# A change to a kernel

A Trainium2 kernel in raw Bass. Each change is traced through the code before it is run; then its result is given, and at the end why.

## The inputs

From the reference program:

~~~python
kernel_name = 'mk_xattn_ffn_d1_seqx_r8_db92a5'
~~~

The reference program's inputs, by name, type and shape:

~~~text
x: float32 [8, 128, 512]
ctx_4096: float32 [8, 128, 512]
L0_xattn_Wq: float32 [512, 4096]
L0_xattn_Wk: float32 [512, 512]
L0_xattn_Wv: float32 [512, 512]
L0_xattn_Wo: float32 [4096, 512]
L0_ffn_weight: float32 [512, 512]
L0_ffn_bias: float32 [512]
L0_ffn_gate_w: float32 [8, 512]
L0_ffn_in_channel_scale: float32 [8, 512]
L0_ffn_out_channel_scale: float32 [8, 512]
~~~

## The kernel

This version passes the check below. Parts that the changes do not touch are left out, as marked.

~~~python
import concourse.bass as bass
from concourse import mybir
from contextlib import ExitStack
HI, LO = 0, 1
TERMS = ((HI, HI), (HI, LO), (LO, HI))
def xattn_ffn(nc, x, ctx, wq, wk, wv, wo, ffn_w, ffn_b, gate_w, in_cs, out_cs, out):
    fp32 = mybir.dt.float32
    f32r = mybir.dt.float32r
    ALU = mybir.AluOpType
    ACT = mybir.ActivationFunctionType
    AX = mybir.AxisListType
    P = 128
    B, T, D = x.shape
    HC = D // P
    HEADS = wq.shape[1] // P
    G = wk.shape[1] // P
    QH = 4
    QUADS = HEADS // G // QH
    KEYS = 2 * T
    KC = KEYS // P
    E = gate_w.shape[0]
    HALF = 4
    NHALF = B // HALF
    UNITS = NHALF * QH
    PRE_UNITS = 2 * B + 2 * G * NHALF
    SCALE = float(P) ** -0.5
    EPS = 1e-5
    OS = 4
    LEAD = 3
    NB = KEYS // 32
    QB = P // 32
    es = ExitStack()
    with es:
        def sb(stack, name, shape, dt=fp32):
            return stack.enter_context(nc.sbuf_tensor(name, shape, dt))
        def sem(name):
            return es.enter_context(nc.semaphore(name))
        k_park = nc.dram_tensor("k_park", (G, P, B, 2, KEYS), fp32).ap()
        v_park = nc.dram_tensor("v_park", (G, P, B, 2, KC, P), fp32).ap()
        p_park = nc.dram_tensor("p_park", (4, QB, P, KC * QH * 32), fp32).ap()
        r_park = nc.dram_tensor("r_park", (4, P * QH), fp32).ap()
        xT = sb(es, "xT", [P, 2, HC, B * T], f32r)
        acc = sb(es, "acc", [P, B, D])
        wq_pair = sb(es, "wq_pair", [P, 2, HC, QH * P], f32r)
        raw_a = sb(es, "raw_a", [P, HC, D])
        raw_b = sb(es, "raw_b", [P, QH, D])
        ident = sb(es, "ident", [P, P])
# ... lines 48 to 54 left out
        rstd = sb(es, "rstd", [P, 2 * B])
        neg_half = sb(es, "neg_half", [P, 1])
        gate_raw = sb(es, "gate_raw", [P, D])
        scales = sb(es, "scales", [P, 2, D], f32r)
        nmax = sb(es, "nmax", [P, 2, 2])
        esum = sb(es, "esum", [P, 2, QH])
        rsum = sb(es, "rsum", [P, 2, QH])
        bias_b = sb(es, "bias_b", [P, D])
        gateT = sb(es, "gateT", [P, HC, E])
        with ExitStack() as pre:
            wv_pair = sb(pre, "wv_pair", [P, 2, HC, D], f32r)
            craw = sb(pre, "craw", [P, B, D])
            cT = sb(pre, "cT", [P, 2, HC, B * T], f32r)
# ... lines 68 to 70 left out
        with ExitStack() as att:
            kg = sb(att, "kg", [P, B, 2, KEYS], f32r)
            vg = sb(att, "vg", [P, B, 2, KC, P], f32r)
            qT = sb(att, "qT", [P, 2, QH, B * T], f32r)
            wo_pair = sb(att, "wo_pair", [P, 2, QH, D], f32r)
            prob = sb(att, "prob", [P, 2, 2, KEYS])
            p_turned = sb(att, "p_turned", [P, 2, NB, QH, 32])
            p_high = sb(att, "p_high", [P, QB, KC, QH * 32], f32r)
            r_all = sb(att, "r_all", [P, 2, P, QH])
            p_low = sb(att, "p_low", [P, 2, QB, KC, QH * 32], f32r)
            oT = sb(att, "oT", [P, 2, QH, T], f32r)
            gmin = sb(att, "gmin", [P, 1])
            gbias = sb(att, "gbias", [P, 1])
            gfac = sb(att, "gfac", [P, B])
            gexp = sb(att, "gexp", [P, E])
            gsum = sb(att, "gsum", [P, 1])
            grec = sb(att, "grec", [P, 1])
            route3 = sb(att, "route3", [P, P])
            routeT = sb(att, "routeT", [P, T], f32r)
        with ExitStack() as fin:
            yT = sb(fin, "yT", [P, 2, HC, T])
            oscale = sb(fin, "oscale", [P, OS, D])
        sgnT = wq_pair[:, HI]
        z_pair = wq_pair[:, LO].rearrange("p (n s) (c t) -> p n s c t", n=2, c=HC)
        bank = [es.enter_context(nc.psum_tensor(f"bank{i}", [P, 512], fp32)) for i in range(8)]
        s_bank, t_bank, proj_bank = bank[0:2], bank[2:4], bank[6:8]
        av_bank, wo_bank = bank[4], bank[5]
        router_bank = t_bank * (B // 2)
        oscale_bank = [proj_bank[0]] * B
        prod_bank = [proj_bank[1]] * (B - 3) + [wo_bank, s_bank[0]]
        last_prod = [s_bank[1], av_bank]
        x_in = [sem(f"x_in{b}") for b in range(B)]
        c_in = [sem(f"c_in{b}") for b in range(B)]
        wv_in = [sem(f"wv_in{c}") for c in range(HC)]
        wk_in, wq_in, wo_in, gate_in, bias_in, scales_in = (
# ... lines 106 to 112 left out
        zeroed, const_ready = sem("zeroed"), sem("const_ready")
# ... lines 114 to 121 left out
        proj_ready, proj_hi, proj_lo = sem("proj_ready"), sem("proj_hi"), sem("proj_lo")
        first_hi, first_lo = sem("first_hi"), sem("first_lo")
        s_ready, max_ready, exp_ready, turned, p_parked, p_in, r_parked, r_in = (
            [sem(f"{n}{p}") for p in range(2)]
            for n in ("s_ready", "max_ready", "exp_ready", "turned", "p_parked", "p_in", "r_parked",
                      "r_in"))
        rsum_ready, o_scaled = sem("rsum_ready"), sem("o_scaled")
        p_hi, p_lo, av_ready, o_hi, o_lo, wo_ready, wo_free, acc_ready = (
            sem(n) for n in ("p_hi", "p_lo", "av_ready", "o_hi", "o_lo", "wo_ready", "wo_free",
                             "acc_ready"))
        sgn_step, sgn_ready, sgnt_ready, sgnt_copied, gatet_ready, gatet_copied = (
            sem(n) for n in ("sgn_step", "sgn_ready", "sgnt_ready", "sgnt_copied", "gatet_ready",
                             "gatet_copied"))
        yt_ready, yt_copied, logit_ready, gmin_ready, gbias_ready, gexp_ready, route_ready = (
            sem(n) for n in ("yt_ready", "yt_copied", "logit_ready", "gmin_ready", "gbias_ready",
                             "gexp_ready", "route_ready"))
        gsum_ready, grec_ready, gfac_ready = (sem(n) for n in ("gsum_ready", "grec_ready", "gfac_ready"))
        routet_ready, routet_copied, iscale_ready, oscale_ready, oscale_copied = (
            sem(n) for n in ("routet_ready", "routet_copied", "iscale_ready", "oscale_ready",
                             "oscale_copied"))
# ... lines 142 to 147 left out
        def count(g, per_quad, qd, k):
            return g * (QUADS * per_quad) + (per_quad * qd + k)
        def quad_after(g, qd, k):
            return (g, qd + k) if qd + k < QUADS else (g + 1, qd + k - QUADS)
        def step_after(g, qd, t, k):
            return (g, qd, t + k) if t + k < B else (*quad_after(g, qd, 1), t + k - B)
        def pairs(g, qd, t):
            return g * (QUADS * B // 2) + (B // 2 * qd + t // 2 + 1)
        def head_cols(h):
            return slice(h * P, (h + 1) * P)
        def steps(g, qd, k):
            return g * (QUADS * B) + (B * qd + k + 1)
        def open_loop(engine, *semaphores):
            for s in semaphores:
                engine.sem_inc(s, 1)
        @block.sync
        def _(sp):
            wq_v = wq.rearrange("(c p) n -> p c n", p=P)
            wo_v = wo.rearrange("(h p) n -> p h n", p=P)
            def words(pair):
                return pair.bitcast(fp32)
            def load_x(b):
                sp.dma_start(acc[:, b, :], x[b]).then_inc(x_in[b], 16)
            def load_c(b):
                sp.dma_start(craw[:, b, :], ctx[b]).then_inc(c_in[b], 16)
            def load_wq(g, quad, c):
                cols = bass.ds(g * (QUADS * QH * P) + quad * QH * P, QH * P)
                sp.dma_start(raw_a[:, c, :], wq_v[:, c, cols]).then_inc(wq_in, 16)
            def load_wo(g, quad, h):
                head = bass.ds(g * (QUADS * QH) + quad * QH + h, 1)
                sp.dma_start(raw_b[:, h, :], wo_v[:, head, :].rearrange("p a n -> p (a n)")
                             ).then_inc(wo_in, 16)
            def load_k(g, b):
                sp.dma_start(words(kg[:, b, :, :]), k_park[g, :, b, :, :]).then_inc(k_in[b], 16)
            def load_v(g, b):
                sp.dma_start(words(vg[:, b, :, :, :]), v_park[g, :, b, :, :, :]).then_inc(v_in[b], 16)
# ... lines 184 to 239 left out
            def park_p(g, qd, t):
                for p in range(2):
                    sp.wait_ge(turned[p], steps(g, qd, t + 1))
                sp.dma_start(p_park[t % 4].rearrange("i (r j) e -> (i r) (j e)", j=QB),
                             p_turned[:, t % 2].rearrange("p k h q -> p (k h q)")
                             ).then_inc(p_parked[t % 2], 16)
                sp.wait_ge(rsum_ready, steps(g, qd, t + 1))
                sp.dma_start(r_park[t % 4].rearrange("(q h) -> q h", h=QH), rsum[:, t % 2]
                             ).then_inc(r_parked[t % 2], 16)
            def fetch_p(g, qd, t, first=False):
                sp.wait_ge(p_parked[t % 2], 16 * pairs(g, qd, t))
                if not first:
                    sp.wait_ge(av_ready, steps(g, qd, t - 1))
                sp.dma_start(words(p_low[:, t % 2]).rearrange("p i c q -> p i (c q)"),
                             p_park[t % 4].rearrange("i p e -> p i e")).then_inc(p_in[t % 2], 16)
            def fetch_r(g, qd, t, first=False):
                sp.wait_ge(r_parked[t % 2], 16 * pairs(g, qd, t))
                if not first:
                    sp.wait_ge(o_scaled, steps(g, qd, t - 2))
                sp.dma_start(r_all[:, t % 2].rearrange("p q h -> p (q h)"),
                             r_park[t % 4].rearrange("(a n) -> a n", a=1).broadcast_to((P, P * QH))
                             ).then_inc(r_in[t % 2], 16)
            park_p(0, 0, 0)
            fetch_p(0, 0, 0, first=True)
            fetch_r(0, 0, 0, first=True)
            park_p(0, 0, 1)
            fetch_p(0, 0, 1, first=True)
            def step(g, qd, t, last):
                final = last and qd == QUADS - 1
                first = g == 0 and qd == 0 and t == 0
                if not first and not (final and t + 1 >= B):
                    fetch_p(*step_after(g, qd, t, 1))
                if not (final and t + LEAD - 1 >= B):
                    park_p(*step_after(g, qd, t, LEAD - 1))
                if not (final and t + 1 >= B):
                    fetch_r(*step_after(g, qd, t, 1), first)
                if not final:
                    for h in {1: (0, 1), 5: (2,), 6: (3,)}.get(t, ()):
                        sp.wait_ge(wo_lo, count(g, QH, qd, QH))
                        load_wo(*quad_after(g, qd, 1), h)
                    ng, nqd = quad_after(g, qd, 1)
                    for c in {2: (0, 1), 3: (2,), 4: (3,)}.get(t, ()):
                        sp.wait_ge(wq_lo, count(ng, QH, nqd, QH))
                        if last:
                            sp.dma_start(raw_a[:, c, :], ffn_w[c * P:(c + 1) * P, :]).then_inc(ffn_in[c], 16)
                        else:
                            load_wq(*quad_after(g, qd, 2), c)
                if qd == QUADS - 1 and not last:
                    for p in range(2):
                        sp.wait_ge(s_ready[p], steps(g, qd, t + 1))
                    sp.wait_ge(av_ready, steps(g, qd, t + 1))
                    load_k(g + 1, t)
                    load_v(g + 1, t)
            def group(g, last):
                for qd in range(QUADS):
                    for t in range(B):
                        step(g, qd, t, last)
# ... lines 297 to 306 left out
        @block.gpsimd
        def _(pool):
            open_loop(pool, p_lo)
            pool.memset(ident[:, :], 0.0).then_inc(zeroed, 1)
            pool.memset(neg_half[:, :], -0.5).then_inc(const_ready, 1)
            pool.memset(scales[:, :, :].bitcast(fp32), 0.0).then_inc(zeroed, 1)
            pool.wait_ge(zeroed, 1)
            pool.affine_select(out=ident[:, :], in_=ident[:, :], compare_op=ALU.not_equal, fill=1.0,
                               base=0, pattern=[[-1, P]], channel_multiplier=1
                               ).then_inc(const_ready, 1)
            def split_lo(pair, raw, c, hi_sem, hi_count, lo_sem):
                pool.wait_ge(hi_sem, hi_count)
                nc.gpsimd.tensor_tensor(pair[:, LO, c, :], raw[:, c, :], pair[:, HI, c, :],
                                        ALU.subtract).then_inc(lo_sem, 1)
            def make_rstd(i):
                sign = 1.0 if i < B else -1.0
                col = slice(i, i + 1)
                pool.wait_ge(mv_ready, i + 1)
                nc.gpsimd.tensor_scalar(vare[:, col], mv[:, i, 1:2], EPS, None, ALU.add
                                        ).then_inc(rstd_step, 1)
                pool.wait_ge(rstd_step, 3 * i + 1)
                nc.gpsimd.tensor_tensor(rstd0[:, col], vare[:, col], neg_half[:, :], ALU.pow
                                        ).then_inc(rstd_step, 1)
                pool.wait_ge(rstd_step, 3 * i + 2)
                nc.gpsimd.tensor_scalar(nwt[:, col], rstd0[:, col], rstd0[:, col], vare[:, col],
                                        ALU.mult, ALU.mult).then_inc(rstd_step, 1)
                pool.wait_ge(rstd_step, 3 * i + 3)
                nc.gpsimd.tensor_scalar(nwt3[:, col], nwt[:, col], -0.5 * sign, 1.5 * sign, ALU.mult,
                                        ALU.add).then_inc(rstd_ready, 1)
                pool.wait_ge(rstd_ready, 2 * i + 1)
                nc.gpsimd.tensor_tensor(rstd[:, col], rstd0[:, col], nwt3[:, col], ALU.mult
                                        ).then_inc(rstd_ready, 1)
            pool.wait_ge(const_ready, 2)
            for b in range(B):
                make_rstd(b)
# ... lines 342 to 345 left out
            def bias_add(b):
                pool.wait_ge(y_ready, B + b + 1)
                nc.gpsimd.tensor_tensor(acc[:, b], acc[:, b], bias_b[:, :], ALU.add
                                        ).then_inc(bias_added, 1)
            def ffn_add(b):
                pool.wait_ge(scaled_ready, b + 1)
                pool.wait_ge(bias_added, b + 1)
                nc.gpsimd.tensor_tensor(acc[:, b], acc[:, b], oscale[:, b % OS], ALU.add
                                        ).then_inc(out_ready, 1)
            def p_rest(g, qd, t):
                pool.wait_ge(p_hi, steps(g, qd, t + 1))
                part = p_low[:, t % 2].rearrange("p i c q -> p (i c q)")
                nc.gpsimd.tensor_tensor(part, part.bitcast(fp32),
                                        p_high[:, :].rearrange("p i c q -> p (i c q)"),
                                        ALU.subtract).then_inc(p_lo, 1)
            def wq_rest(g, qd, h):
                cols = head_cols(h)
                pool.wait_ge(wq_hi, count(g, QH, qd, h + 1))
                nc.gpsimd.tensor_tensor(wq_pair[:, LO, :, cols], raw_a[:, :, cols],
                                        wq_pair[:, HI, :, cols], ALU.subtract).then_inc(wq_lo, 1)
            def wo_rest(g, qd, h):
                pool.wait_ge(wo_hi, count(g, QH, qd, h + 1))
                nc.gpsimd.tensor_tensor(wo_pair[:, LO, h, :], raw_b[:, h, :], wo_pair[:, HI, h, :],
                                        ALU.subtract).then_inc(wo_lo, 1)
# ... lines 370 to 383 left out
            def step(g, qd, t, last):
                if t == 0:
                    for h in range(QH):
                        wo_rest(g, qd, h)
                p_rest(*step_after(g, qd, t, 1))
                if t >= B - 3 and not last:
                    wq_rest(*quad_after(g, qd, 2), t - (B - 3))
                if t == 1 and not (last and qd == QUADS - 1):
                    wq_rest(*quad_after(g, qd, 1), 3)
                if last and qd == QUADS - 2 and 3 <= t < 3 + HC:
                    sgn(t - 3)
            def final_step(t):
                g, qd = G - 1, QUADS - 1
                if t + 1 < B:
                    p_rest(g, qd, t + 1)
                make_rstd(B + t - 1)
                if t >= 2:
                    bias_add(t - 2)
                if t >= 4:
                    ffn_add(t - 4)
            def group(g, last):
                for qd in range(QUADS):
                    for t in range(B):
                        if last and qd == QUADS - 1 and t > 0:
                            final_step(t)
                        else:
                            step(g, qd, t, last)
# ... lines 411 to 428 left out
        def _(act):
            open_loop(act, *exp_ready, p_hi, o_hi)
            def copy(dst, src):
                return nc.scalar.activation(dst, src, ACT.Copy)
            def split_hi(pair, raw, c, sem_):
                copy(pair[:, HI, c, :], raw[:, c, :]).then_inc(sem_, 1)
            def xt_half(b):
                act.wait_ge(xt_ready, b + 1)
                copy(xT[:, HI, :, b * T:(b + 1) * T],
                     t_bank[0][:, :].rearrange("p (c t) -> p c t", c=HC)).then_inc(xt_hi, 1)
            def ct_half(b):
                act.wait_ge(ct_ready, b + 1)
                copy(cT[:, HI, :, b * T:(b + 1) * T],
                     t_bank[1][:, :].rearrange("p (c t) -> p c t", c=HC)).then_inc(ct_hi, 1)
# ... lines 443 to 500 left out
            def exps(g, qd, t, p, first=False):
                act.wait_ge(max_ready[p], steps(g, qd, t + 1))
                act.wait_ge(turned[p], steps(g, qd, t))
                if not first:
                    act.wait_ge(rsum_ready, steps(g, qd, t - 1))
                for j in range(2):
                    h = 2 * p + j
                    ins = nc.scalar.activation(prob[:, p, j], s_bank[p][:, j * KEYS:(j + 1) * KEYS],
                                               ACT.Exp, bias=nmax[:, p, j:j + 1],
                                               accum_out=esum[:, t % 2, h:h + 1])
                ins.then_inc(exp_ready[p], 1)
            def p_half(g, qd, t, first=False):
                act.wait_ge(p_in[t % 2], 16 * pairs(g, qd, t))
                if not first:
                    act.wait_ge(av_ready, steps(g, qd, t))
                    act.wait_ge(p_lo, steps(g, qd, t))
                copy(p_high[:, :].rearrange("p i c q -> p (i c q)"),
                     p_low[:, t % 2].bitcast(fp32).rearrange("p i c q -> p (i c q)")).then_inc(p_hi, 1)
# ... lines 519 to 532 left out
            def o_half(g, qd, t):
                act.wait_ge(o_scaled, steps(g, qd, t))
                act.wait_ge(wo_ready, steps(g, qd, t))
                copy(oT[:, HI].rearrange("p h (i q) -> p h i q", i=QB),
                     av_bank[:, :].rearrange("p (i h q) -> p h i q", i=QB, h=QH)).then_inc(o_hi, 1)
            def sgn_copy(c):
                act.wait_ge(sgnt_ready, c + 1)
                copy(sgnT[:, c, :], proj_bank[c % 2][:, :]).then_inc(sgnt_copied, 1)
            def routet_copy(b):
                act.wait_ge(routet_ready, b + 1)
                act.wait_ge(oscale_ready, b)
                copy(routeT[:, :], router_bank[b][:, 0:T]).then_inc(routet_copied, 1)
            def oscale_copy(b):
                act.wait_ge(oscale_ready, b + 1)
                if b >= OS:
                    act.wait_ge(out_ready, b - OS + 1)
                act.wait_ge(gfac_ready, b + 1)
                nc.scalar.activation(oscale[:, b % OS], oscale_bank[b][:, :], ACT.Copy,
                                     scale=gfac[:, b:b + 1]).then_inc(oscale_copied, 1)
            def z_half(b):
                act.wait_ge(z_ready, b + 1)
                if b >= 2:
                    act.wait_ge(ffn_ready, b - 1)
                copy(z_pair[:, b % 2, HI], router_bank[b][:, :].rearrange("p (c t) -> p c t", c=HC)
                     ).then_inc(z_hi, 1)
            def yt_copy(b):
                act.wait_ge(yt_ready, b + 1)
                if b >= 2:
                    act.wait_ge(z_ready, b - 1)
                    act.wait_ge(logit_ready, b - 1)
                copy(yT[:, b % 2], router_bank[b][:, :].rearrange("p (c t) -> p c t", c=HC)
                     ).then_inc(yt_copied, 1)
            def gate_exp(b):
                act.wait_ge(gbias_ready, b + 1)
                if b >= 1:
                    act.wait_ge(gsum_ready, b)
                nc.scalar.activation(gexp[:, :], router_bank[b][:, 0:E], ACT.Exp, bias=gbias[:, :],
                                     scale=rstd[:, B + b:B + b + 1]).then_inc(gexp_ready, 1)
            def step(g, qd, t, last):
                final, ahead = last and qd == QUADS - 1, step_after(g, qd, t, LEAD)
                if t == 0:
                    wo_half(g, qd, 0)
                    wo_half(g, qd, 1)
                    wo_half(g, qd, 2)
                o_half(g, qd, t)
                if t == 0:
                    wo_half(g, qd, 3)
                exps(*ahead, 0)
                p_half(*step_after(g, qd, t, 1))
                if t >= B - 3 and not last:
                    wq_half(*quad_after(g, qd, 2), t - (B - 3))
                if t == 1 and not final:
                    wq_half(*quad_after(g, qd, 1), 3)
                if not final:
                    q_half(*quad_after(g, qd, 1), t)
                exps(*ahead, 1)
                if final:
                    sgn_copy(0)
                    sgn_copy(1)
            def ffn_norm(b):
                i = B + b
                if b == 0:
                    act.wait_ge(sgn_ready, HC)
                elif b >= 2:
                    act.wait_ge(yt_ready, b - 1)
                act.wait_ge(mv_ready, i + 1)
                nc.scalar.activation(y[:, i % 2], acc[:, b, :], ACT.Identity, bias=mv[:, i, 0:1],
                                     scale=-1.0).then_inc(y_ready, 1)
            def final_step(t):
                g, qd = G - 1, QUADS - 1
                if t >= 3:
                    z_half(t - 3)
                    oscale_copy(t - 3)
                ffn_norm(t - 1)
                o_half(g, qd, t)
                if t >= 2:
                    gate_exp(t - 2)
                if t + 1 < B:
                    p_half(g, qd, t + 1)
                if t + LEAD < B:
                    exps(g, qd, t + LEAD, 0)
                if t == 1:
                    sgn_copy(2)
                    sgn_copy(3)
                if t + LEAD < B:
                    exps(g, qd, t + LEAD, 1)
                if t >= 2:
                    routet_copy(t - 2)
                yt_copy(t - 1)
            def group(g, last):
                for qd in range(QUADS):
                    for t in range(B):
                        if last and qd == QUADS - 1 and t > 0:
                            final_step(t)
                        else:
                            step(g, qd, t, last)
# ... lines 629 to 652 left out
            routet_copy(B - 1)
            oscale_copy(B - 2)
            z_half(B - 1)
            oscale_copy(B - 1)
        @block.vector
        def _(dve):
            open_loop(dve, *max_ready, rsum_ready, *turned, o_lo, acc_ready)
            def subtract(dst, a, b):
                return nc.vector.tensor_tensor(dst, a, b, ALU.subtract)
            def layer_stats(i, b):
                nc.vector.bn_stats(stats[:, i % 2], acc[:, b, :]).then_inc(stats_ready, 1)
                dve.wait_ge(stats_ready, i + 1)
                nc.vector.bn_aggr(mv[:, i], stats[:, i % 2]).then_inc(mv_ready, 1)
            def layer_norm(i, b):
                dve.wait_ge(rstd_ready, 2 * i + 2)
                nc.vector.tensor_scalar(y[:, i % 2], acc[:, b, :], mv[:, i, 0:1], rstd[:, i:i + 1],
                                        ALU.subtract, ALU.mult).then_inc(y_ready, 1)
            def xt_rest(b):
                dve.wait_ge(xt_hi, b + 1)
                part = xT[:, :, :, b * T:(b + 1) * T]
                subtract(part[:, LO], t_bank[0][:, :].rearrange("p (c t) -> p c t", c=HC),
                         part[:, HI]).then_inc(xt_lo, 1)
            def ct_rest(b):
                dve.wait_ge(ct_hi, b + 1)
                part = cT[:, :, :, b * T:(b + 1) * T]
                subtract(part[:, LO], t_bank[1][:, :].rearrange("p (c t) -> p c t", c=HC),
                         part[:, HI]).then_inc(ct_lo, 1)
# ... lines 680 to 707 left out
            for u in range(G * NHALF):
                if u == 6:
                    dve.wait_ge(scales_hi, 3)
                    subtract(scales[32:32 + E], y[32:32 + E], scales[32:32 + E]).then_inc(scales_ready, 1)
                for kc in range(KC):
                    n = 2 * B + 2 * u + kc
# ... lines 714 to 717 left out
            def q_rest(g, qd, u, first=False):
                half, h = divmod(u, QH)
                done = 0
                if first and u == QH - 1:
                    done = T
                    dve.wait_ge(first_hi, 1)
                    nc.vector.scalar_tensor_tensor(qT[:, LO, h, 0:T], proj_bank[u % 2][:, 0:T], SCALE,
                                                   qT[:, HI, h, 0:T], ALU.mult, ALU.subtract
                                                   ).then_inc(first_lo, 1)
                dve.wait_ge(proj_hi, count(g, UNITS, qd, PRE_UNITS + u + 1))
                cols = slice(half * 512 + done, (half + 1) * 512)
                nc.vector.scalar_tensor_tensor(qT[:, LO, h, cols], proj_bank[u % 2][:, done:512], SCALE,
                                               qT[:, HI, h, cols], ALU.mult, ALU.subtract
                                               ).then_inc(proj_lo, 1)
            def row_max(g, qd, t, p):
                dve.wait_ge(s_ready[p], steps(g, qd, t + 1))
                nc.vector.tensor_reduce(nmax[:, p], s_bank[p][:, :].rearrange(
                    "p (h k) -> p h k", h=2), AX.X, ALU.max, negate=True).then_inc(max_ready[p], 1)
            def row_recip(g, qd, t, first=False):
                for p in range(2):
                    dve.wait_ge(exp_ready[p], steps(g, qd, t + 1))
                if not first:
                    dve.wait_ge(r_parked[t % 2], 16 * pairs(g, qd, t) - 16)
                nc.vector.reciprocal(rsum[:, t % 2], esum[:, t % 2]).then_inc(rsum_ready, 1)
            def turn(g, qd, t, p, first=False):
                dve.wait_ge(exp_ready[p], steps(g, qd, t + 1))
                if not first:
                    dve.wait_ge(p_parked[t % 2], 16 * pairs(g, qd, t) - 16)
                nc.vector.transpose(
                    p_turned[:, t % 2, :, 2 * p:2 * p + 2, :].rearrange("p k h q -> p h k q"),
                    prob[:, p].rearrange("p h (k e) -> p h k e", e=32)).then_inc(turned[p], 1)
            def accumulate(g, qd, t):
                dve.wait_ge(wo_ready, steps(g, qd, t + 1))
                nc.vector.tensor_tensor(acc[:, t], wo_bank[:, :], acc[:, t], ALU.add
                                        ).then_inc(acc_ready, 1)
            def o_scale(g, qd, t):
                dve.wait_ge(av_ready, steps(g, qd, t + 1))
                dve.wait_ge(r_in[t % 2], 16 * pairs(g, qd, t))
                o = av_bank[:, :].rearrange("p (i h q) -> p i h q", i=QB, h=QH)
                nc.vector.tensor_tensor(o, o, r_all[:, t % 2].rearrange("p (i q) h -> p i h q", i=QB),
                                        ALU.mult).then_inc(o_scaled, 1)
            def o_rest(g, qd, t):
                dve.wait_ge(o_hi, steps(g, qd, t + 1))
                subtract(oT[:, LO].rearrange("p h (i q) -> p h i q", i=QB),
                         av_bank[:, :].rearrange("p (i h q) -> p h i q", i=QB, h=QH),
                         oT[:, HI].rearrange("p h (i q) -> p h i q", i=QB)).then_inc(o_lo, 1)
            def ffn_stats(b):
                dve.wait_ge(acc_ready, steps(G - 1, QUADS - 1, b + 1))
                layer_stats(B + b, b)
            def z_make(b):
                dve.wait_ge(iscale_ready, b + 1)
                nc.vector.tensor_tensor(router_bank[b][:, :], router_bank[b][:, :],
                                        yT[:, b % 2].rearrange("p c t -> p (c t)"), ALU.mult
                                        ).then_inc(z_ready, 1)
            def z_rest(b):
                dve.wait_ge(z_hi, b + 1)
                subtract(z_pair[:, b % 2, LO],
                         router_bank[b][:, :].rearrange("p (c t) -> p c t", c=HC),
                         z_pair[:, b % 2, HI]).then_inc(z_lo, 1)
            def gate_max(b):
                dve.wait_ge(logit_ready, b + 1)
                nc.vector.tensor_reduce(gmin[:, :], router_bank[b][:, 0:E], AX.X, ALU.min
                                        ).then_inc(gmin_ready, 1)
                dve.wait_ge(gmin_ready, b + 1)
                dve.wait_ge(rstd_ready, 2 * (B + b) + 2)
                if b >= 1:
                    dve.wait_ge(gexp_ready, b)
                nc.vector.tensor_scalar(gbias[:, :], gmin[:, :], rstd[:, B + b:B + b + 1], -1.0, ALU.mult,
                                        ALU.mult).then_inc(gbias_ready, 1)
            def gate_route(b):
                dve.wait_ge(gexp_ready, b + 1)
                if b >= 1:
                    dve.wait_ge(routet_ready, b)
                blocks = route3[:, :].bitcast(f32r).rearrange("p (r e) -> p r e", r=4)
                nc.vector.tensor_scalar(blocks[:, 0:2, 0:E],
                                        gexp[:, :].unsqueeze(1).to_broadcast([P, 2, E]),
                                        1.0, None, ALU.mult).then_inc(route_hi, 1)
                dve.wait_ge(route_hi, b + 1)
                subtract(blocks[:, 2, 0:E], gexp[:, :], blocks[:, 0, 0:E]).then_inc(route_ready, 1)
            def gate_factor(b):
                nc.vector.tensor_reduce(gsum[:, :], gexp[:, :], AX.X, ALU.add).then_inc(gsum_ready, 1)
                dve.wait_ge(gsum_ready, b + 1)
                nc.vector.reciprocal(grec[:, :], gsum[:, :]).then_inc(grec_ready, 1)
                dve.wait_ge(grec_ready, b + 1)
                nc.vector.tensor_scalar(gfac[:, b:b + 1], grec[:, :], grec[:, :],
                                        rstd[:, B + b:B + b + 1], ALU.mult, ALU.mult
                                        ).then_inc(gfac_ready, 1)
            def ffn_scale(b):
                dve.wait_ge(ffn_ready, b + 1)
                dve.wait_ge(oscale_copied, b + 1)
                nc.vector.tensor_tensor(oscale[:, b % OS], prod_bank[b][:, :], oscale[:, b % OS], ALU.mult
                                        ).then_inc(scaled_ready, 1)
# ... lines 810 to 820 left out
            def step(g, qd, t, last):
                final, ahead = last and qd == QUADS - 1, step_after(g, qd, t, LEAD)
                o_scale(g, qd, t)
                row_max(*ahead, 0)
                o_rest(g, qd, t)
                turn(*ahead, 0)
                row_max(*ahead, 1)
                if not final:
                    q_rest(*quad_after(g, qd, 1), t)
                turn(*ahead, 1)
                row_recip(*ahead)
                if not final:
                    accumulate(g, qd, t)
            def final_step(t):
                g, qd = G - 1, QUADS - 1
                accumulate(g, qd, t - 1)
                if t >= 3:
                    z_make(t - 3)
                if t > 1:
                    ffn_stats(t - 1)
                o_scale(g, qd, t)
                if t == 1:
                    ffn_stats(t - 1)
                if t >= 2:
                    gate_max(t - 2)
                if t >= 3:
                    z_rest(t - 3)
                o_rest(g, qd, t)
                if t + LEAD < B:
                    row_max(g, qd, t + LEAD, 0)
                if t >= 2:
                    gate_route(t - 2)
                if t + LEAD < B:
                    row_max(g, qd, t + LEAD, 1)
                    turn(g, qd, t + LEAD, 0)
                if t >= 2:
                    gate_factor(t - 2)
                if 3 <= t < B - 1:
                    ffn_scale(t - 3)
                if t + LEAD < B:
                    turn(g, qd, t + LEAD, 1)
                    row_recip(g, qd, t + LEAD)
            def group(g, last):
                for qd in range(QUADS):
                    if last and qd == QUADS - 1:
                        dve.wait_ge(route3_zeroed, 1)
                    for t in range(B):
                        if last and qd == QUADS - 1 and t > 0:
                            final_step(t)
                        else:
                            step(g, qd, t, last)
            for u in range(QH):
                q_rest(0, 0, u, first=True)
            for t in range(LEAD):
                row_max(0, 0, t, 0)
                row_max(0, 0, t, 1)
                turn(0, 0, t, 0, first=t < 2)
                turn(0, 0, t, 1, first=t < 2)
# ... lines 879 to 904 left out
        def _(pe):
# ... lines 906 to 996 left out
            def attend(g, qd, t):
                if qd == 0:
                    pe.wait_ge(v_in[t], 16 * (g + 1))
                pe.wait_ge(o_lo, steps(g, qd, t))
                n = 0
                pe.wait_ge(p_hi, steps(g, qd, t + 1))
                for vs, ps in ((HI, p_high), (LO, p_high), (HI, p_low[:, t % 2])):
                    if n == 2 * KC:
                        pe.wait_ge(p_lo, steps(g, qd, t + 1))
                    for kc in range(KC):
                        last = nc.tensor.matmul(av_bank[:, :], vg[:, t, vs, kc, :], ps[:, :, kc, :],
                                                start=(n == 0), stop=(n == 3 * KC - 1))
                        n += 1
                last.then_inc(av_ready, 1)
# ... lines 1011 to 1037 left out
            def y_transpose(b):
                pe.wait_ge(y_ready, B + b + 1)
                if b >= 2:
                    pe.wait_ge(z_lo, b - 1)
                for c in range(HC):
                    last = nc.tensor.transpose(router_bank[b][:, c * T:(c + 1) * T],
                                               y[:, b % 2, c * P:(c + 1) * P], ident[:, :])
                last.then_inc(yt_ready, 1)
            def logits(b):
                pe.wait_ge(yt_copied, b + 1)
                for c in range(HC):
                    last = nc.tensor.matmul(router_bank[b][:, 0:E], yT[:, b % 2, c, :],
                                            gateT[:, c, :], start=(c == 0), stop=(c == HC - 1))
                last.then_inc(logit_ready, 1)
            def route_transpose(b):
                pe.wait_ge(route_ready, b + 1)
                nc.tensor.transpose(router_bank[b][:, 0:T], route3[:, :], ident[:, :]
                                    ).then_inc(routet_ready, 1)
            def channel_scales(b):
                pe.wait_ge(routet_copied, b + 1)
                for c in range(HC):
                    last = nc.tensor.matmul(router_bank[b][:, c * T:(c + 1) * T],
                                            scales[:, 0, c * P:(c + 1) * P], routeT[:, :],
                                            start=True, stop=True)
                last.then_inc(iscale_ready, 1)
                if b == 0:
                    pe.wait_ge(sgnt_copied, HC)
                else:
                    pe.wait_ge(oscale_copied, b)
                nc.tensor.matmul(oscale_bank[b][:, :], routeT[:, :], scales[:, 1, :], start=True,
                                 stop=True).then_inc(oscale_ready, 1)
            def ffn_product(b, parts=(HI, LO)):
                for s in parts:
                    if s == LO:
                        pe.wait_ge(z_lo, b + 1)
                    else:
                        if b == 0:
                            pe.wait_ge(sgnt_copied, HC)
                        elif b < B - 3:
                            pe.wait_ge(scaled_ready, b)
                        elif b == B - 3:
                            pe.wait_ge(acc_ready, steps(G - 1, QUADS - 1, B))
                        else:
                            pe.wait_ge(exp_ready[0], steps(G - 1, QUADS - 1, B))
                        pe.wait_ge(z_hi, b + 1)
                    for c in range(HC):
                        last = nc.tensor.matmul(prod_bank[b][:, :], z_pair[:, b % 2, s, c, :],
                                                sgnT[:, c, :], start=(s == HI and c == 0),
                                                stop=(s == LO and c == HC - 1))
                    if s == LO:
                        last.then_inc(ffn_ready, 1)
# ... lines 1089 to 1101 left out
            def step(g, qd, t, last):
                final, ahead = last and qd == QUADS - 1, step_after(g, qd, t, LEAD)
                attend(g, qd, t)
                scores(*ahead, 0)
                if not final:
                    q_unit(*quad_after(g, qd, 1), t)
                scores(*ahead, 1)
                if final:
                    sgn_transpose(0)
                    sgn_transpose(1)
                project_out(g, qd, t, (0, 1, 2, 3))
            def final_step(t):
                g, qd = G - 1, QUADS - 1
                attend(g, qd, t)
                if LEAD <= t < B - 1 and t + LEAD >= B:
                    ffn_product(t - 3, (HI,))
                if t >= 2:
                    logits(t - 2)
                if t + LEAD < B:
                    scores(g, qd, t + LEAD, 0)
                    scores(g, qd, t + LEAD, 1)
                if t == 1:
                    sgn_transpose(2)
                    sgn_transpose(3)
                if LEAD <= t < B - 1:
                    ffn_product(t - 3, (HI, LO) if t + LEAD < B else (LO,))
                project_out(g, qd, t, (0, 1))
                if t >= 2:
                    route_transpose(t - 2)
                y_transpose(t - 1)
                project_out(g, qd, t, (2, 3))
                if t >= 2:
                    channel_scales(t - 2)
            def group(g, last):
                for qd in range(QUADS):
                    for t in range(B):
                        if last and qd == QUADS - 1 and t > 0:
                            final_step(t)
                        else:
                            step(g, qd, t, last)
# ... lines 1142 to 1148 left out
            pe.wait_ge(gatet_copied, 1)
            for g in range(G - 1):
                group(g, False)
            pe.wait_ge(scales_ready, 1)
            group(G - 1, True)
            logits(B - 2)
            ffn_product(B - 4)
            y_transpose(B - 1)
            route_transpose(B - 2)
            ffn_product(B - 3, (HI,))
            logits(B - 1)
            channel_scales(B - 2)
            ffn_product(B - 3, (LO,))
# ... lines 1162 to 1166 left out
_INS = ["x", "ctx_4096", "L0_xattn_Wq", "L0_xattn_Wk", "L0_xattn_Wv", "L0_xattn_Wo", "L0_ffn_weight",
        "L0_ffn_bias", "L0_ffn_gate_w", "L0_ffn_in_channel_scale", "L0_ffn_out_channel_scale"]
def kernel(**inputs):
# ... lines 1170 to 1174 left out
    for name in _INS:
        a = np.ascontiguousarray(inputs[name])
        arrays[f"in_{name}"] = a
        args.append(nc.dram_tensor(f"in_{name}", a.shape, mybir.dt.from_np(a.dtype),
                                   kind="ExternalInput").ap())
    args.append(nc.dram_tensor("out_y", arrays["in_x"].shape, mybir.dt.float32,
# ... lines 1181 to 1185 left out
~~~

## The check

Each version is built for the chip and then run in the instruction-level simulator with its race detector on. The run must end, and the outputs must be finite and agree with the reference within bounds. A version can fail by a data race, a semaphore race, a deadlock, NaN or inf, wrong values, a read of memory that it has not written, or a refusal by the build. The simulator fills memory that was never written with NaN and refuses most reads of bytes that still belong to an earlier tile.

## Change 1, to the kernel above

~~~diff
--- before.py
+++ after.py
@@ -38,7 +38,7 @@
         k_park = nc.dram_tensor("k_park", (G, P, B, 2, KEYS), fp32).ap()
         v_park = nc.dram_tensor("v_park", (G, P, B, 2, KC, P), fp32).ap()
         p_park = nc.dram_tensor("p_park", (4, QB, P, KC * QH * 32), fp32).ap()
-        r_park = nc.dram_tensor("r_park", (4, P * QH), fp32).ap()
+        r_park = nc.dram_tensor("r_park", (4, QB, QH, 32), fp32).ap()
         xT = sb(es, "xT", [P, 2, HC, B * T], f32r)
         acc = sb(es, "acc", [P, B, D])
         wq_pair = sb(es, "wq_pair", [P, 2, HC, QH * P], f32r)
@@ -58,7 +58,8 @@
         scales = sb(es, "scales", [P, 2, D], f32r)
         nmax = sb(es, "nmax", [P, 2, 2])
         esum = sb(es, "esum", [P, 2, QH])
-        rsum = sb(es, "rsum", [P, 2, QH])
+        rsum = sb(es, "rsum", [P, 2, 32])
+        r_turned = sb(es, "r_turned", [P, 2, 32])
         bias_b = sb(es, "bias_b", [P, D])
         gateT = sb(es, "gateT", [P, HC, E])
         with ExitStack() as pre:
@@ -76,13 +77,11 @@
             prob = sb(att, "prob", [P, 2, 2, KEYS])
             p_turned = sb(att, "p_turned", [P, 2, NB, QH, 32])
             p_high = sb(att, "p_high", [P, QB, KC, QH * 32], f32r)
-            r_all = sb(att, "r_all", [P, 2, P, QH])
+            r_all = sb(att, "r_all", [P, 2, P * QH])
             p_low = sb(att, "p_low", [P, 2, QB, KC, QH * 32], f32r)
             oT = sb(att, "oT", [P, 2, QH, T], f32r)
-            gmin = sb(att, "gmin", [P, 1])
             gbias = sb(att, "gbias", [P, 1])
             gfac = sb(att, "gfac", [P, B])
-            gexp = sb(att, "gexp", [P, E])
             gsum = sb(att, "gsum", [P, 1])
             grec = sb(att, "grec", [P, 1])
             route3 = sb(att, "route3", [P, P])
@@ -96,6 +95,8 @@
         s_bank, t_bank, proj_bank = bank[0:2], bank[2:4], bank[6:8]
         av_bank, wo_bank = bank[4], bank[5]
         router_bank = t_bank * (B // 2)
+        gmin = [bank_[:, 2 * P:2 * P + 1] for bank_ in router_bank]
+        gexp = [bank_[:, 3 * P:3 * P + E] for bank_ in router_bank]
         oscale_bank = [proj_bank[0]] * B
         prod_bank = [proj_bank[1]] * (B - 3) + [wo_bank, s_bank[0]]
         last_prod = [s_bank[1], av_bank]
@@ -125,7 +126,7 @@
             [sem(f"{n}{p}") for p in range(2)]
             for n in ("s_ready", "max_ready", "exp_ready", "turned", "p_parked", "p_in", "r_parked",
                       "r_in"))
-        rsum_ready, o_scaled = sem("rsum_ready"), sem("o_scaled")
+        rsum_ready, r_ready, o_scaled = sem("rsum_ready"), sem("r_ready"), sem("o_scaled")
         p_hi, p_lo, av_ready, o_hi, o_lo, wo_ready, wo_free, acc_ready = (
             sem(n) for n in ("p_hi", "p_lo", "av_ready", "o_hi", "o_lo", "wo_ready", "wo_free",
                              "acc_ready"))
@@ -243,9 +244,10 @@
                 sp.dma_start(p_park[t % 4].rearrange("i (r j) e -> (i r) (j e)", j=QB),
                              p_turned[:, t % 2].rearrange("p k h q -> p (k h q)")
                              ).then_inc(p_parked[t % 2], 16)
-                sp.wait_ge(rsum_ready, steps(g, qd, t + 1))
-                sp.dma_start(r_park[t % 4].rearrange("(q h) -> q h", h=QH), rsum[:, t % 2]
-                             ).then_inc(r_parked[t % 2], 16)
+                sp.wait_ge(r_ready, steps(g, qd, t + 1))
+                for i in range(QB):
+                    sp.dma_start(r_park[t % 4, i], r_turned[32 * i:32 * i + QH, t % 2]
+                                 ).then_inc(r_parked[t % 2], 16)
             def fetch_p(g, qd, t, first=False):
                 sp.wait_ge(p_parked[t % 2], 16 * pairs(g, qd, t))
                 if not first:
@@ -253,11 +255,11 @@
                 sp.dma_start(words(p_low[:, t % 2]).rearrange("p i c q -> p i (c q)"),
                              p_park[t % 4].rearrange("i p e -> p i e")).then_inc(p_in[t % 2], 16)
             def fetch_r(g, qd, t, first=False):
-                sp.wait_ge(r_parked[t % 2], 16 * pairs(g, qd, t))
+                sp.wait_ge(r_parked[t % 2], 16 * QB * pairs(g, qd, t))
                 if not first:
                     sp.wait_ge(o_scaled, steps(g, qd, t - 2))
-                sp.dma_start(r_all[:, t % 2].rearrange("p q h -> p (q h)"),
-                             r_park[t % 4].rearrange("(a n) -> a n", a=1).broadcast_to((P, P * QH))
+                sp.dma_start(r_all[:, t % 2],
+                             r_park[t % 4].rearrange("(a i) h q -> a (i h q)", a=1).broadcast_to((P, P * QH))
                              ).then_inc(r_in[t % 2], 16)
             park_p(0, 0, 0)
             fetch_p(0, 0, 0, first=True)
@@ -310,6 +312,7 @@
             pool.memset(ident[:, :], 0.0).then_inc(zeroed, 1)
             pool.memset(neg_half[:, :], -0.5).then_inc(const_ready, 1)
             pool.memset(scales[:, :, :].bitcast(fp32), 0.0).then_inc(zeroed, 1)
+            pool.memset(rsum[:, :, :], 0.0).then_inc(zeroed, 1)
             pool.wait_ge(zeroed, 1)
             pool.affine_select(out=ident[:, :], in_=ident[:, :], compare_op=ALU.not_equal, fill=1.0,
                                base=0, pattern=[[-1, P]], channel_multiplier=1
@@ -564,9 +567,7 @@
                      ).then_inc(yt_copied, 1)
             def gate_exp(b):
                 act.wait_ge(gbias_ready, b + 1)
-                if b >= 1:
-                    act.wait_ge(gsum_ready, b)
-                nc.scalar.activation(gexp[:, :], router_bank[b][:, 0:E], ACT.Exp, bias=gbias[:, :],
+                nc.scalar.activation(gexp[b], router_bank[b][:, 0:E], ACT.Exp, bias=gbias[:, :],
                                      scale=rstd[:, B + b:B + b + 1]).then_inc(gexp_ready, 1)
             def step(g, qd, t, last):
                 final, ahead = last and qd == QUADS - 1, step_after(g, qd, t, LEAD)
@@ -607,10 +608,10 @@
                 o_half(g, qd, t)
                 if t >= 2:
                     gate_exp(t - 2)
+                if t + LEAD < B:
+                    exps(g, qd, t + LEAD, 0)
                 if t + 1 < B:
                     p_half(g, qd, t + 1)
-                if t + LEAD < B:
-                    exps(g, qd, t + LEAD, 0)
                 if t == 1:
                     sgn_copy(2)
                     sgn_copy(3)
@@ -656,7 +657,7 @@
             oscale_copy(B - 1)
         @block.vector
         def _(dve):
-            open_loop(dve, *max_ready, rsum_ready, *turned, o_lo, acc_ready)
+            open_loop(dve, *max_ready, rsum_ready, r_ready, *turned, o_lo, acc_ready)
             def subtract(dst, a, b):
                 return nc.vector.tensor_tensor(dst, a, b, ALU.subtract)
             def layer_stats(i, b):
@@ -736,9 +737,11 @@
             def row_recip(g, qd, t, first=False):
                 for p in range(2):
                     dve.wait_ge(exp_ready[p], steps(g, qd, t + 1))
+                nc.vector.reciprocal(rsum[:, t % 2, 0:QH], esum[:, t % 2]).then_inc(rsum_ready, 1)
+                dve.wait_ge(rsum_ready, steps(g, qd, t + 1))
                 if not first:
-                    dve.wait_ge(r_parked[t % 2], 16 * pairs(g, qd, t) - 16)
-                nc.vector.reciprocal(rsum[:, t % 2], esum[:, t % 2]).then_inc(rsum_ready, 1)
+                    dve.wait_ge(r_parked[t % 2], 16 * QB * (pairs(g, qd, t) - 1))
+                nc.vector.transpose(r_turned[:, t % 2], rsum[:, t % 2]).then_inc(r_ready, 1)
             def turn(g, qd, t, p, first=False):
                 dve.wait_ge(exp_ready[p], steps(g, qd, t + 1))
                 if not first:
@@ -753,9 +756,8 @@
             def o_scale(g, qd, t):
                 dve.wait_ge(av_ready, steps(g, qd, t + 1))
                 dve.wait_ge(r_in[t % 2], 16 * pairs(g, qd, t))
-                o = av_bank[:, :].rearrange("p (i h q) -> p i h q", i=QB, h=QH)
-                nc.vector.tensor_tensor(o, o, r_all[:, t % 2].rearrange("p (i q) h -> p i h q", i=QB),
-                                        ALU.mult).then_inc(o_scaled, 1)
+                nc.vector.tensor_tensor(av_bank[:, :], av_bank[:, :], r_all[:, t % 2], ALU.mult
+                                        ).then_inc(o_scaled, 1)
             def o_rest(g, qd, t):
                 dve.wait_ge(o_hi, steps(g, qd, t + 1))
                 subtract(oT[:, LO].rearrange("p h (i q) -> p h i q", i=QB),
@@ -776,13 +778,13 @@
                          z_pair[:, b % 2, HI]).then_inc(z_lo, 1)
             def gate_max(b):
                 dve.wait_ge(logit_ready, b + 1)
-                nc.vector.tensor_reduce(gmin[:, :], router_bank[b][:, 0:E], AX.X, ALU.min
+                nc.vector.tensor_reduce(gmin[b], router_bank[b][:, 0:E], AX.X, ALU.min
                                         ).then_inc(gmin_ready, 1)
                 dve.wait_ge(gmin_ready, b + 1)
                 dve.wait_ge(rstd_ready, 2 * (B + b) + 2)
                 if b >= 1:
                     dve.wait_ge(gexp_ready, b)
-                nc.vector.tensor_scalar(gbias[:, :], gmin[:, :], rstd[:, B + b:B + b + 1], -1.0, ALU.mult,
+                nc.vector.tensor_scalar(gbias[:, :], gmin[b], rstd[:, B + b:B + b + 1], -1.0, ALU.mult,
                                         ALU.mult).then_inc(gbias_ready, 1)
             def gate_route(b):
                 dve.wait_ge(gexp_ready, b + 1)
@@ -790,12 +792,12 @@
                     dve.wait_ge(routet_ready, b)
                 blocks = route3[:, :].bitcast(f32r).rearrange("p (r e) -> p r e", r=4)
                 nc.vector.tensor_scalar(blocks[:, 0:2, 0:E],
-                                        gexp[:, :].unsqueeze(1).to_broadcast([P, 2, E]),
+                                        gexp[b].unsqueeze(1).to_broadcast([P, 2, E]),
                                         1.0, None, ALU.mult).then_inc(route_hi, 1)
                 dve.wait_ge(route_hi, b + 1)
-                subtract(blocks[:, 2, 0:E], gexp[:, :], blocks[:, 0, 0:E]).then_inc(route_ready, 1)
+                subtract(blocks[:, 2, 0:E], gexp[b], blocks[:, 0, 0:E]).then_inc(route_ready, 1)
             def gate_factor(b):
-                nc.vector.tensor_reduce(gsum[:, :], gexp[:, :], AX.X, ALU.add).then_inc(gsum_ready, 1)
+                nc.vector.tensor_reduce(gsum[:, :], gexp[b], AX.X, ALU.add).then_inc(gsum_ready, 1)
                 dve.wait_ge(gsum_ready, b + 1)
                 nc.vector.reciprocal(grec[:, :], gsum[:, :]).then_inc(grec_ready, 1)
                 dve.wait_ge(grec_ready, b + 1)
@@ -833,19 +835,28 @@
                     accumulate(g, qd, t)
             def final_step(t):
                 g, qd = G - 1, QUADS - 1
-                accumulate(g, qd, t - 1)
-                if t >= 3:
+                if t + LEAD < B:
+                    accumulate(g, qd, t - 1)
+                    if t >= 3:
+                        z_make(t - 3)
+                    if t > 1:
+                        ffn_stats(t - 1)
+                    o_scale(g, qd, t)
+                    if t == 1:
+                        ffn_stats(t - 1)
+                    else:
+                        gate_max(t - 2)
+                    if t >= 3:
+                        z_rest(t - 3)
+                    o_rest(g, qd, t)
+                else:
                     z_make(t - 3)
-                if t > 1:
+                    accumulate(g, qd, t - 1)
+                    o_scale(g, qd, t)
+                    z_rest(t - 3)
+                    o_rest(g, qd, t)
+                    gate_max(t - 2)
                     ffn_stats(t - 1)
-                o_scale(g, qd, t)
-                if t == 1:
-                    ffn_stats(t - 1)
-                if t >= 2:
-                    gate_max(t - 2)
-                if t >= 3:
-                    z_rest(t - 3)
-                o_rest(g, qd, t)
                 if t + LEAD < B:
                     row_max(g, qd, t + LEAD, 0)
                 if t >= 2:
@@ -869,6 +880,7 @@
                             final_step(t)
                         else:
                             step(g, qd, t, last)
+            dve.wait_ge(zeroed, 3)
             for u in range(QH):
                 q_rest(0, 0, u, first=True)
             for t in range(LEAD):
@@ -1055,6 +1067,7 @@
                                     ).then_inc(routet_ready, 1)
             def channel_scales(b):
                 pe.wait_ge(routet_copied, b + 1)
+                pe.wait_ge(gsum_ready, b + 1)
                 for c in range(HC):
                     last = nc.tensor.matmul(router_bank[b][:, c * T:(c + 1) * T],
                                             scales[:, 0, c * P:(c + 1) * P], routeT[:, :],
@@ -1113,7 +1126,7 @@
             def final_step(t):
                 g, qd = G - 1, QUADS - 1
                 attend(g, qd, t)
-                if LEAD <= t < B - 1 and t + LEAD >= B:
+                if t + LEAD >= B:
                     ffn_product(t - 3, (HI,))
                 if t >= 2:
                     logits(t - 2)
@@ -1152,7 +1165,7 @@
             pe.wait_ge(scales_ready, 1)
             group(G - 1, True)
             logits(B - 2)
-            ffn_product(B - 4)
+            ffn_product(B - 4, (LO,))
             y_transpose(B - 1)
             route_transpose(B - 2)
             ffn_product(B - 3, (HI,))
~~~

### Trace

**Step 1. The diff in order.**
- `r_park` becomes (4, QB, QH, 32). `rsum` becomes [P, 2, 32], and `r_turned` [P, 2, 32] is new. `r_all` is flattened.
- `gmin` and `gexp` leave SBUF for columns 256 and 384.. of `router_bank[b]` (`t_bank`).
- New semaphore `r_ready`. `park_p` sends QB small DMAs, and `fetch_r` waits on `16 * QB * pairs`.
- Pool clears `rsum` and increments `zeroed`.
- ACT: `gate_exp` drops its `gsum_ready` wait. `exps(.., 0)` and `p_half` swap in `final_step`.
- DVE: `r_ready` is opened. `row_recip` gains a transpose, and its park wait moves. `o_scale` uses flat operands. The gate helpers use the new APs. `final_step` gets a second order for `t + LEAD >= B`. A `zeroed` wait is added.
- PE: `channel_scales` waits on `gsum_ready`. `ffn_product(t - 3, (HI,))` also runs at t = B-1. The tail keeps only LO for B-4.

**Step 2. Sizes.** `P = 128`, `QH = 4`, QB = 4. One q unit per `t` with four batches to 512 columns gives T = 128. The load table `{1: .., 5: .., 6: ..}` fits B = 8, so B = 8 is used; LEAD = 3. SBUF grows by 224 + 256 bytes per partition and loses the two gate tensors. The total cannot be formed from the printed lines, so no sum is made.

**Step 3. Does the turned reciprocal land in the right columns?** The Trainium skill says the DVE transpose works on independent 32×32 blocks. Block i gives `r_turned[32i+h, q] = rsum[32i+q, h]`. The DMA source `r_turned[32 * i:32 * i + QH, t % 2]` is (4, 32), the same as `r_park[t % 4, i]`. The broadcast read flattens to (i h q), the order in which `o_half` reads `av_bank` ("p (i h q)"). One PSUM input and one SBUF input in `o_scale` is legal for VectorE. Values match.

**Step 4. Are columns 4..31 of `rsum` written first?** `pool.memset(rsum[:, :, :], 0.0)` is the third `zeroed` increment, and `dve.wait_ge(zeroed, 3)` stands before the first `q_rest`, hence before any `row_recip`. Closed by that wait.

**Step 5. Counts of the reciprocal path.** `open_loop` gives `rsum_ready` and `r_ready` 1 each.
- t = 0: the reciprocal makes `rsum_ready` 2, and the transpose waits `steps(0,0,1)` = 2. SP waits for `r_ready` 2. Four DMAs make `r_parked[0]` 64, which is what `fetch_r` needs with pairs = 1.
- t = 2: the transpose waits 64·(2-1) = 64, meaning the park of t = 0 is complete. `fetch_r` waits 128.
- Last, t = 7 of a quad: pairs = base + 4, and the transpose needs 64·(base + 3), the park of t = 5.

Could increments of two parks mix on one semaphore? `park_p(t+2)` is issued after `fetch_r(t)` waited for its full count. No mixing. `r_park` slot t%4 is reused only after `r_ready` for t, and DVE issued that transpose after `o_scale(t-4)` had waited on `r_in`. Closed.

**Step 6. Moved gate tensors.** The moved operands are fp32, and no DVE instruction has two PSUM tensor inputs: `subtract(blocks[:, 2, 0:E], gexp[b], blocks[:, 0, 0:E])` pairs PSUM with SBUF. `channel_scales(b)` overwrites columns 384.., and `pe.wait_ge(gsum_ready, b + 1)` holds it until the last `gexp` read. `gate_exp(b)` writes the other bank from `gexp[b-1]`, so dropping its wait costs no data.

Does anything share the bank at the same time? `gate_route(b)` raises `route_ready`, after which PE may run `route_transpose(b)` into columns 0:T of `router_bank[b]`. DVE's `gate_factor(b)` still has to read `gexp[b]` in that bank, and `route_transpose` waits only for `route_ready`. The Trainium skill's PSUM page says that a TensorE write and a VectorE read of one bank × quadrant at once collide even at disjoint columns. From b = 0 (t = 2) this overlap is possible. It depends on timing, and the bytes differ.

**Step 7. The swap on ACT.** `exps(t + 3, 0)` needs `max_ready[0]` from `row_max(t + 3, 0)`, which DVE issues after `o_rest(t)`. `o_rest(t)` needs `o_half(t)`, which is earlier on ACT. `p_half(t + 1)` is not needed for it. For t ≤ 4 no cycle arises here. At t ≥ 5 `exps` is not issued.

**Step 8. `ffn_product(4, (HI,))` at t = 7.** It waits `scaled_ready` 4, from `ffn_scale(3)` in DVE step 6, and `z_hi` 5, from ACT's `z_half(4)` after DVE's `z_make(4)`. `z_make(4)` now stands first in the new branch and needs `iscale_ready` 5 from `channel_scales(4)` in PE step 6. Taken alone this makes no cycle. The tail's `(LO,)` completes the group.

**Step 9. The new DVE order at t = 5.** 5 + 3 < 8 is false, so DVE takes the else branch:

`z_make(2)`, `accumulate(.., 4)`, `o_scale(.., 5)`, `z_rest(2)`, `o_rest(.., 5)`, `gate_max(3)`, `ffn_stats(4)`.

ACT's `final_step(5)` issues `z_half(2)`, `oscale_copy(2)`, `ffn_norm(4)`, then `o_half(g, qd, 5)`. The diff touches only lines after that `o_half`.

Does either engine need the other's later instruction?
- `ffn_norm(4)` has i = 12 and executes `act.wait_ge(mv_ready, 13)`. The increments so far are 8 from the x norms (`make_rstd(i)` waits `mv_ready` i+1 for i < 8) and 4 from `ffn_stats(0..3)`, total 12. Number 13 is the `bn_aggr` in `layer_stats(12, 4)`, issued by `ffn_stats(4)`.
- `o_rest(5)` executes `dve.wait_ge(o_hi, steps(g, qd, 6))`. With base = g·QUADS·8 + 8·qd this is base + 7. `o_hi` holds 1 from `open_loop` plus base + 5 from the halves up to t = 4, so base + 6. The missing increment is that of `o_half(5)`.

Thus DVE stands at `o_rest(5)` waiting for `o_half(5)`. ACT stands at `ffn_norm(4)`, before `o_half(5)`, waiting for `ffn_stats(4)`, which is behind `o_rest(5)` on DVE.

**Step 10. Can anything break that cycle?** Both are waits in in-order streams. `mv_ready` is raised in the printed code only by `layer_stats`, on DVE. `o_hi` is raised only by `o_half` and its opening increment. In the first branch (t ≤ 4) `ffn_stats(t - 1)` precedes `o_rest(t)`, so steps 1 to 4 proceed. In the old order it did so for every t. The cycle is closed on every schedule, whichever value G and QUADS have. A different B only moves it to t = B - 3.

**Step 11. Omitted lines.** The bodies of `project_out`, `scores`, `q_half`, `q_unit`, `product`, `last_product`, `last_out`, `sgn`, `sgn_transpose`, `wo_half`, `wq_half`, `xt_transpose`, `ct_transpose` and `kernel` are wholly or partly left out; none is assumed, and the cycle rests only on printed waits.

**Step 12. Weighing.** The reciprocal path and the zero fill hold. The bank overlap of step 6 can come earlier, at t = 2, but depends on timing and on how disjoint columns are judged. The ACT/DVE cycle at t = 5 of the last quad is certain. The forecast is that the run never ends: ACT waits at `mv_ready` 13 and DVE waits for the matching `o_hi`.

Verdict before the run: it deadlocks (chance of passing: 3 in 100).

### Result

The version failed with a data race.

~~~text
PsumBankConflict: PSUM bank conflict (core 0): DVE READ(bank2) and the earlier PE WRITE(bank2) both use PSUM bank 2, partitions 0-31, and nothing orders them: the earlier instruction is PE instruction #3045 and engine DVE is only synchronized with PE instructions through #3038.
Prior Instruction I-9347 :  PE Matmult wait:S[route_ready]>=1 out=[dt.float32@bank2_set:[[512, 128], [1, 128]]] in=[dt.float32@ident_set:[[128, 128], [1, 128]], dt.float32@route3_set:[[128, 128], [1, 128]]] start_tensor_calc=True stop_tensor_calc=True is_transpose=True tile_size=(128, 128) tile_position=(0, 0)  update:S[routet_ready]++1
Current Instruction I-5204 : DVE TensorReduce out=[dt.float32@gsum_set:[[1, 128], [1, 1]]] in=[dt.float32@bank2_set+384:[[512, 128], [1, 8]]] op=AluOpType.add axis=AxisListType.X  update:S[gsum_ready]++1
~~~

## Trying a fix

Steps 6 and 9 already hold the two faults. PE #3045 (I-9347), `route_transpose` on `route_ready` 1, meets DVE's I-5204, the `gate_factor` reduction of `gexp[0]` at bank2+384. Reduce before raising `route_ready`; run `ffn_stats` before `o_rest` for `mv_ready` 13.

~~~diff
--- before.py
+++ after.py
@@ -795,8 +795,9 @@
                                         gexp[b].unsqueeze(1).to_broadcast([P, 2, E]),
                                         1.0, None, ALU.mult).then_inc(route_hi, 1)
+                nc.vector.tensor_reduce(gsum[:, :], gexp[b], AX.X, ALU.add).then_inc(gsum_ready, 1)
                 dve.wait_ge(route_hi, b + 1)
+                dve.wait_ge(gsum_ready, b + 1)
                 subtract(blocks[:, 2, 0:E], gexp[b], blocks[:, 0, 0:E]).then_inc(route_ready, 1)
             def gate_factor(b):
-                nc.vector.tensor_reduce(gsum[:, :], gexp[b], AX.X, ALU.add).then_inc(gsum_ready, 1)
                 dve.wait_ge(gsum_ready, b + 1)
                 nc.vector.reciprocal(grec[:, :], gsum[:, :]).then_inc(grec_ready, 1)
@@ -855,7 +856,7 @@
                     o_scale(g, qd, t)
                     z_rest(t - 3)
+                    ffn_stats(t - 1)
                     o_rest(g, qd, t)
                     gate_max(t - 2)
-                    ffn_stats(t - 1)
                 if t + LEAD < B:
                     row_max(g, qd, t + LEAD, 0)
~~~

`route_ready` now follows the last DVE read of `gexp[b]`, and `gsum_ready` keeps one increment per batch. `gsum` is rewritten after `gate_factor(b - 1)` waited for `grec_ready`; the old `gate_exp` wait forced the same order in the unprinted tail. `ffn_norm(4)` gets `mv_ready` 13 before `o_rest(5)`. No space is added. The main risk is a later fault that the race hid, in the new tail order or in DVE lines left out. Chance of passing: 84 in 100.

The patched version passed the check.

The pass confirms that nothing in the patched order conflicts under the detector; the patched version was not run on a chip. The patch cures the pair by finishing the reduce before `route_ready`. Neither hunk, nor the added `gsum_ready` wait, was tested alone. It gives up the reduce's later place, and `ffn_stats` after `o_rest` for t ≥ 5. Moving ACT's `ffn_norm` behind `o_half` there would also break the cycle of step 9 and keep the latter.

## Why change 1 failed

The deciding rule comes from the message and the Trainium skill's "PSUM — Partial Sum Buffer": two engines in one bank × quadrant need an order between them, whatever the columns. On a chip an actual overlap raises `PSUM_COLLISION` and mostly gives wrong reads. Before the change `gexp` was an SBUF tensor, so the reduce used no bank. For the wait cycle, `ffn_stats` stood ahead of `o_rest` at every t.

The trace in hindsight. Step 12 weighed the faults wrongly. Step 6 had found this pair at b = 0, t = 2, and stated that disjoint columns still collide, but its remark "It depends on timing" does not hold for this check. Step 12 repeated that and added "on how disjoint columns are judged". The detector objects when "nothing orders them", with no overlap in time needed, so the race was met in the second final step, before the wait cycle at t = 5.

The cycle of steps 9 and 10 follows from the printed waits, but no run shows it, since the race ended the first one. The patched version does not have it: at t = 5 `ffn_stats(4)` precedes `o_rest(5)`, so `ffn_norm(4)` gets its count and `o_half(5)` can follow.

To carry over. When an SBUF temporary moves into spare columns of a PSUM bank, check that every access to it, read or write, is ordered against each access that another engine makes to the same bank and 32-partition quadrant, whatever the columns. When two faults are found, rank an unordered bank pair by where it first occurs, since the detector needs no overlap in time.
